# A change to a kernel

A Trainium2 kernel in raw Bass. Each change is traced through the code before it is run; then its result is given, and at the end why.

## The inputs

From the reference program:

~~~python
kernel_name = 'mk_conv_seq_d1_conv_nchw512_r2_243efe'
_drawn_inputs = setup_inputs
def setup_inputs(seed: int=0):
    np.random.seed(seed)
    _w = jnp.asarray
    def _rec_inputs():
        import jax
        import jax.numpy as jnp
        _gk = jax.random.key(seed)
        x = -9.26e-05 + 0.9999 * jax.random.normal(jax.random.fold_in(_gk, 1), (32, 256, 48, 48), jnp.float32)
        return x
    x = _rec_inputs()
    def _L0_conv_setup():
        import jax, jax.numpy as jnp
        import numpy as np
        G = 32
        EPS = 1e-05
        N_ITER = 10
        def isqrt_newton_schulz(A, num_iters):
            B, dim, _ = A.shape
            normA = jnp.linalg.norm(A.reshape(B, -1), axis=1)[:, None, None]
            Y = A / normA
            I = jnp.eye(dim, dtype=A.dtype)[None]
            Z = jnp.broadcast_to(I, A.shape)
            for _ in range(num_iters):
                T = 0.5 * (3.0 * I - Z @ Y)
                Y = Y @ T
                Z = T @ Z
            return Z / jnp.sqrt(normA)
        key = jax.random.key(seed)
        kx, kw, kb = jax.random.split(key, 3)
        x = jax.random.normal(kx, (32, 256, 48, 48), dtype=jnp.float32)
        weight1 = jnp.eye(G, dtype=jnp.float32)[None] + 0.01 * jax.random.normal(kw, (1, G, G), dtype=jnp.float32)
        bias1 = 0.01 * jax.random.normal(kb, (1, G, 1), dtype=jnp.float32)
        return {'x': x, 'weight1': weight1, 'bias1': bias1}
    _L0_conv_all = _L0_conv_setup()
    _L0_conv_in = {k: v for k, v in _L0_conv_all.items() if k in ('weight1', 'bias1')}
    del _L0_conv_all
    return {'x': x, 'L0_conv_weight1': _L0_conv_in['weight1'], 'L0_conv_bias1': _L0_conv_in['bias1']}
def setup_inputs(seed=0):
    import zlib
    import numpy as np
    out = dict(_drawn_inputs(seed))
    spreads = {}
    factors = {'L0_conv_bias1': 5.583}
    for name, (base, spread) in spreads.items():
        noise = np.random.default_rng([zlib.crc32(name.encode()), seed]).standard_normal(out[name].shape)
        drawn = base * np.exp(spread * noise) if base else spread * noise
        out[name] = jnp.asarray(drawn.astype(out[name].dtype))
    for name, factor in factors.items():
        out[name] = (out[name] * factor).astype(out[name].dtype)
    return out
~~~

## The kernel

This version passes the check below.

~~~python
from contextlib import ExitStack
import concourse.bass as bass
from concourse import mybir
FP32 = mybir.dt.float32
FP32R = mybir.dt.float32r
ALU = mybir.AluOpType
ACT = mybir.ActivationFunctionType
AX = mybir.AxisListType
IMAGES, CHANNELS, PIXELS = 32, 256, 48 * 48
G = 32
P = 128
BLOCKS = P // G
HALVES = CHANNELS // P
SAMPLES = CHANNELS // G * PIXELS
EPS = 1e-5
NEWTON = 10
PAIR = 2
PAIRS = IMAGES // PAIR
SLOTS = 8
PERIOD = SLOTS // PAIR
Q = PAIR * G
SHIFT_PIXELS = PIXELS // 2
PIECES = 3
PIECE = PIXELS // PIECES
IMAGE_PIECES = HALVES * PIECES
TILES = PIECE // G
TILE = G + 4
SHIFT_AT = 1
CENTRE_PARTS = 2
CENTRES = HALVES * CENTRE_PARTS
FILL = 2
BANK = 512
GATHER, NORM, NEXT_0 = 0, 1, 2
FOLD = NEXT_0 + 1 + 2 * (NEWTON - 1)
SPREAD = FOLD + 1
STEPS = SPREAD + 1
ASIDE = NEXT_0 + 8
EXTRA = [int(ASIDE <= t < ASIDE + 4) for t in range(STEPS)]
DVE_OPS = [m + e for m, e in zip([4, 5] + [1] * (STEPS - 3) + [2], EXTRA)]
DVE_TOTAL = sum(DVE_OPS)
PLACES = [1, 2] + list(range(4, STEPS + 2))
FLAT = PAIR * IMAGE_PIECES
STEP_AT = {place: t for t, place in enumerate(PLACES)}
assert PLACES[-1] == 2 * FLAT
def works(*places):
    return [[(w[0], *map(int, w[1:].split("."))) for w in place.split()] for place in places]
BULK = works("", "T1.0", "T1.1", "", "T1.2", "T1.3 T1.4",
             "T1.5", "T1.6", "T1.7", "T1.8", "T1.9 E0", "T1.10",
             "T1.11 T2.0", "T2.1", "T2.2", "T2.3", "T2.4", "T2.5",
             "T2.6", "T2.7", "T2.8", "T2.9", "E1", "T2.10 T2.11")
CENTRE_AT = (1, 2, 3, 4)
FILL_SCALAR = {(0, 0): [(2, "sum")], (0, 1): [(2, (0, 1))], (0, 2): [(2, (2, 3))], (0, 3): [(3, "sum")],
               (1, 0): [(3, (0,))], (1, 1): [(3, (1,))], (1, 2): [(3, (2,))], (1, 3): [(3, (3,))],
               (1, 4): [(4, "sum")], (1, 5): [(4, (0, 1))], (1, 6): [(4, (2,))], (1, 7): [(4, (3,)), (5, "sum")],
               (1, 10): [(5, (0, 1))], (1, 11): [(5, (2, 3))]}
FILL_SHIFT = {(0, 2): 1, (0, 7): 2, (1, 0): 3, (1, 5): 4, (1, 10): 5}
C_COV, C_REST, C_OUTER, C_NORM = 0, G, G + 4, 2 * G + 4
C_PRODUCT, C_NEXT, C_SPREAD, C_OFFSET = 0, G, 2 * Q, 0
def dve_after(step):
    return sum(DVE_OPS[:step + 1])
def dve_needed(step):
    return dve_after(step - 1) - EXTRA[step - 1]
def whiten(nc, x, weight, bias, out):
    x_v = x.rearrange("n (h p) a b -> n p h (a b)", h=HALVES)
    out_v = out.rearrange("n (h p) a b -> n p h (a b)", h=HALVES)
    ctx = ExitStack()
    with ctx:
        def sb(name, shape, dt=FP32):
            return ctx.enter_context(nc.sbuf_tensor(name, shape, dt))
        def pb(name, shape):
            return ctx.enter_context(nc.psum_tensor(name, shape, FP32))
        def sem(name):
            return ctx.enter_context(nc.semaphore(name))
        xs = [sb(f"image{i}", [P, HALVES, PIXELS]) for i in range(SLOTS)]
        xt = [sb(f"transposed{i}", [P, TILES, TILE]) for i in range(IMAGE_PIECES)]
        junk = sb("junk", [P, SHIFT_PIXELS], mybir.dt.bfloat16)
        eye = sb("eye", [P, P])
        eye_col = sb("eye_col", [P, G])
        mean_col = sb("mean_col", [P, G])
        shift_mat = sb("shift_mat", [P, P])
        blocks = sb("blocks", [P, BLOCKS, G])
        pick = sb("pick", [Q, PAIR, BLOCKS, G])
        eps_eye = sb("eps_eye", [Q, G])
        eye15 = sb("eye15", [Q, G])
        w_nat = sb("w_nat", [P, G])
        w_t = sb("w_t", [P, G])
        b_col = sb("b_col", [P, 1])
        shift_sum = sb("shift_sum", [P, 2])
        shift = sb("shift", [P, 2])
        stats = sb("stats", [P, 2, PAIR, G + 1])
        d_col = sb("d_col", [Q, 1])
        d_mask = sb("d_mask", [Q, PAIR])
        outer = sb("outer", [Q, G])
        cov = sb("cov", [Q, G])
        cov_sq = sb("cov_sq", [Q, G])
        col_all = sb("col", [P, 11])
        col = col_all[0:Q, :]
        yz = sb("yz", [Q, 2, G])
        t_mat = sb("t_mat", [Q, G])
        folded = sb("folded", [Q, BLOCKS, G])
        apply_w = sb("apply_w", [P, 2, PAIR, BLOCKS, G])
        y_bias = sb("y_bias", [P, 2, PAIR])
        credits = sb("credits", [P, 24])
        ROW, ROOT, RECIP, TWICE, HALF_RN, HALF_ROOT, RECIP2, QUOTIENT, RSQ = (col[:, i:i + 1] for i in range(9))
        cov_ps = pb("cov_ps", [P, 2, BANK])
        y_ps = pb("y_ps", [P, 2, 2, BANK])
        chain_ps = pb("chain_ps", [P, BANK])
        shift_ps = pb("shift_ps", [P, BANK])
        consts_in = sem("consts_in")
        first_in = sem("first_in")
        loaded = [[sem(f"loaded{i}_{h}") for h in range(HALVES)] for i in range(SLOTS)]
        stored = [[sem(f"stored{i}_{h}") for h in range(HALVES)] for i in range(SLOTS)]
        eye_ready = sem("eye_ready")
        setup_pool = sem("setup_pool")
        setup_dve = sem("setup_dve")
        shift_mat_ready = sem("shift_mat_ready")
        consts_ready = sem("consts_ready")
        summed = sem("summed")
        shift_ready = sem("shift_ready")
        shift_copied = sem("shift_copied")
        centred = sem("centred")
        transposed = sem("transposed")
        cov_done = sem("cov_done")
        cov_read = sem("cov_read")
        chain_pe = sem("chain_pe")
        chain_dve = sem("chain_dve")
        chain_act = sem("chain_act")
        y_done = sem("y_done")
        y_read = sem("y_read")
        block = ctx.enter_context(nc.Block())
        def exists(r, c):
            return not isinstance(r, int) or 0 <= c < PAIRS
        def image(r, c, i):
            return PAIR * PERIOD * r + PAIR * c + i
        def slot_of(c, i):
            return PAIR * (c % PERIOD) + i
        def later(c, i, d):
            return c + (i + d) // PAIR, (i + d) % PAIR
        def filling(r, c):
            return isinstance(r, int) and c < FILL
        def places(r, c):
            for f in range(FLAT):
                for m in range(2):
                    if f == 0 and m == 0:
                        t, pair = STEP_AT[2 * FLAT], c - 2
                    else:
                        t, pair = STEP_AT.get(2 * f + m), c - 1
                    yield f, m, t if exists(r, pair) else None, pair
        def output_at(c, f):
            pair, flat = (c - 2, f - 1) if f else (c - 3, FLAT - 1)
            return pair, flat // IMAGE_PIECES, flat % IMAGE_PIECES
        def phases(eng, phase):
            for c in range(PAIRS + 3):
                phase(0, c)
        def evenly(r, c):
            return isinstance(r, int) and c >= PAIRS
        def by_piece(r, c, i):
            return isinstance(r, int) and (c, i) == (PAIRS - 1, PAIR - 1)
        @block.sync
        def _(sp):
            for n in range(SLOTS):
                for h in range(HALVES):
                    a = 0
                    if n == h == 0:
                        a = SHIFT_PIXELS
                        sp.dma_start(xs[n][:, h, 0:a], x_v[n, :, h, 0:a]).then_inc(first_in, 16)
                    sp.dma_start(xs[n][:, h, a:], x_v[n, :, h, a:]).then_inc(loaded[n][h], 16)
                if n == PAIR - 1:
                    for b in range(BLOCKS):
                        sp.dma_start(w_nat[G * b:G * (b + 1), :], weight[0]).then_inc(consts_in, 16)
                        sp.dma_start(b_col[G * b:G * (b + 1), :], bias[0]).then_inc(consts_in, 16)
            for r in range(IMAGES // SLOTS - 1):
                for n in range(SLOTS):
                    for h in range(HALVES):
                        sp.wait_ge(stored[n][h], 16 * r + 16)
                        src = x_v[SLOTS * r + SLOTS + n, :, h, :]
                        sp.dma_start(xs[n][:, h, :], src).then_inc(loaded[n][h], 16)
        @block.gpsimd
        def _(pool):
            nc.gpsimd.memset(eye[:], 0.0).then_inc(setup_pool, 1)
            pool.wait_ge(setup_pool, 1)
            nc.gpsimd.affine_select(out=eye[:], in_=eye[:], compare_op=ALU.not_equal, fill=1.0, base=0,
                                    pattern=[[-1, P]], channel_multiplier=1).then_inc(eye_ready, 1)
        @block.scalar
        def _(act):
            def sum_shift(r, c, i):
                n = image(r, c, i)
                if isinstance(n, int) and n == 0:
                    act.wait_ge(first_in, 16)
                else:
                    act.wait_ge(loaded[slot_of(c, i)][0], 16 * (r + c // PERIOD) + 16)
                nc.scalar.activation(junk[:], xs[slot_of(c, i)][:, 0, 0:SHIFT_PIXELS], ACT.Identity,
                                     accum_out=shift_sum[:, i:i + 1]).then_inc(summed, 1)
            def centre(r, c, i, k):
                n = image(r, c, i)
                h, o = k // CENTRE_PARTS, k % CENTRE_PARTS * (PIXELS // CENTRE_PARTS)
                if k == 0:
                    act.wait_ge(shift_ready, n + 1)
                    nc.scalar.copy(shift[:, i:i + 1], shift_ps[:, 0:1]).then_inc(shift_copied, 1)
                    act.wait_ge(shift_copied, n + 1 + 1)
                part = xs[slot_of(c, i)][:, h, o:o + PIXELS // CENTRE_PARTS]
                if not (isinstance(n, int) and n == k == 0):
                    act.wait_ge(loaded[slot_of(c, i)][h], 16 * (r + c // PERIOD) + 16)
                nc.scalar.activation(part, part, ACT.Identity, bias=shift[:, i:i + 1]).then_inc(centred, 1)
            def output(r, c, i, q, even):
                m = IMAGE_PIECES * image(r, c, i) + q
                h, o = q // PIECES, q % PIECES * PIECE
                if i == 0 and q == 0:
                    act.wait_ge(chain_dve, DVE_TOTAL * (PERIOD * r + c) + DVE_TOTAL)
                act.wait_ge(y_done, m + 1)
                slot = xs[slot_of(c, i)]
                if even:
                    src = y_ps[:, q % 2, :, 0:PIECE // 2]
                    dst = slot[:, h, o:o + PIECE].rearrange("p (t s) -> p t s", t=2)
                else:
                    src = y_ps[:, q % 2].rearrange("p t s -> p (t s)")[:, 0:PIECE]
                    dst = slot[:, h, o:o + PIECE]
                nc.scalar.activation(dst, src, ACT.Identity,
                                     bias=y_bias[:, c % 2, i:i + 1]).then_inc(y_read, 1)
                if by_piece(r, c, i):
                    act.wait_ge(y_read, m + 1 + 2)
                    act.dma_start(out_v[image(r, c, i), :, h, o:o + PIECE], slot[:, h, o:o + PIECE]).then_inc(
                        stored[slot_of(c, i)][h], 16)
                elif q % PIECES == PIECES - 1:
                    act.wait_ge(y_read, m + 1 + 2)
                    n = image(r, c, i)
                    dst = out_v[n, :, h, :] if isinstance(n, int) else out_v[bass.ds(n, 1), :, h, :].rearrange("o p s -> p (o s)")
                    act.dma_start(dst, slot[:, h, :]).then_inc(stored[slot_of(c, i)][h], 16)
            def root(r, c, half):
                s = PERIOD * r + c
                if half:
                    act.wait_ge(chain_dve, DVE_TOTAL * s + dve_after(NORM))
                    nc.scalar.activation(HALF_ROOT, HALF_RN, ACT.Sqrt, scale=0.5).then_inc(chain_act, 1)
                else:
                    act.wait_ge(chain_pe, STEPS * s + NORM + 1)
                    nc.scalar.activation(ROOT, chain_ps[0:Q, C_NORM:C_NORM + 1], ACT.Sqrt).then_inc(chain_act, 1)
            def phase(r, c):
                for f in range(FLAT):
                    i, q = f // IMAGE_PIECES, f % IMAGE_PIECES
                    if f in (1, 2) and exists(r, c - 1):
                        root(r, c - 1, f == 2)
                    done = output_at(c, f)
                    if exists(r, done[0]):
                        output(r, *done, evenly(r, c))
                    ahead = later(c, i, 2)
                    if filling(r, c):
                        for n, what in FILL_SCALAR.get((c, f), []):
                            if what == "sum":
                                sum_shift(0, n // PAIR, n % PAIR)
                            else:
                                for k in what:
                                    centre(0, n // PAIR, n % PAIR, k)
                    elif exists(r, ahead[0]):
                        if q == 0:
                            sum_shift(r, *ahead)
                        for k, at in enumerate(CENTRE_AT):
                            if q == at:
                                centre(r, *ahead, k)
            for i in range(PAIR):
                sum_shift(0, 0, i)
                for k in range(CENTRES):
                    centre(0, 0, i, k)
            phases(act, phase)
            for n in range(SLOTS):
                for h in range(HALVES):
                    stores = IMAGES // SLOTS + (PIECES - 1 if n == SLOTS - 1 else 0)
                    act.wait_ge(stored[n][h], 16 * stores)
        @block.vector
        def _(dve):
            done = [0]
            def then(ins):
                done[0] += 1
                ins.then_inc(setup_dve, 1)
                dve.wait_ge(setup_dve, done[0])
            dve.wait_ge(eye_ready, 1)
            for b in range(BLOCKS):
                rows = slice(G * b, G * (b + 1))
                then(nc.vector.tensor_copy(eye_col[rows, :], eye[rows, rows]))
            for b in range(BLOCKS):
                then(nc.vector.tensor_scalar(shift_mat[:, G * b:G * (b + 1)], eye_col[:],
                                             -1.0 / (BLOCKS * SHIFT_PIXELS), None, ALU.mult))
            ahead = [shift_copied, shift_mat_ready] + [cov_read, y_read] * 2 + [cov_done] * IMAGE_PIECES
            for i, free in enumerate(ahead):
                nc.vector.memset(credits[:, i:i + 1], 0.0).then_inc(free, 1)
            for padded in (col_all, blocks):
                then(nc.vector.memset(padded[:], 0.0))
            for b in range(BLOCKS):
                then(nc.vector.memset(blocks[G * b:G * (b + 1), b, :], 1.0))
            for tiles in xt:
                then(nc.vector.memset(tiles[:, :, G:G + 1], 1.0))
            def transpose(r, c, i, k):
                q, part = k // 2, k % 2
                h, o = q // PIECES, q % PIECES
                a = PIECE // 2 * part
                of_half = PIECE * o + a
                if of_half % (PIXELS // CENTRE_PARTS) == 0:
                    dve.wait_ge(centred, CENTRES * image(r, c, i) + CENTRE_PARTS * h + of_half // (PIXELS // CENTRE_PARTS) + 1)
                if part == 0:
                    dve.wait_ge(cov_done, IMAGE_PIECES * image(r, c, i) + q + 1)
                dst = xt[q][:, TILES // 2 * part:TILES // 2 * (part + 1), 0:G]
                nc.vector.transpose(dst, xs[slot_of(c, i)][:, h, of_half:of_half + PIECE // 2]).then_inc(transposed, 1)
            def covariance_out(r, c, i):
                n = image(r, c, i)
                dve.wait_ge(cov_done, IMAGE_PIECES * (n + 1) + IMAGE_PIECES)
                nc.vector.tensor_copy(stats[:, c % 2, i, :], cov_ps[:, i, 0:G + 1]).then_inc(cov_read, 1)
            def diagonal(dst, src, n, rows, count):
                return nc.vector.tensor_tensor(
                    dst, src.unsqueeze(2).to_broadcast([rows, n, count, G]),
                    blocks[0:rows, 0:count, :].unsqueeze(1).to_broadcast([rows, n, count, G]), ALU.mult)
            def chain(r, c, t):
                s = PERIOD * r + c
                at = [dve_after(t - 1) if t else 0]
                dve.wait_ge(chain_pe, STEPS * s + t + 1)
                def link(ins):
                    at[0] += 1
                    ins.then_inc(chain_dve, 1)
                    dve.wait_ge(chain_dve, DVE_TOTAL * s + at[0])
                product = chain_ps[0:Q, C_PRODUCT:C_PRODUCT + G]
                following = chain_ps[0:Q, C_NEXT:C_NEXT + 2 * G].rearrange("p (m g) -> p m g", m=2)
                if t == GATHER:
                    link(nc.vector.tensor_copy(d_col[:], chain_ps[0:Q, C_REST:C_REST + 1]))
                    link(nc.vector.scalar_tensor_tensor(out=outer[:], in0=chain_ps[0:Q, C_OUTER:C_OUTER + G],
                                                        scalar=d_col[:, 0:1], in1=eps_eye[:],
                                                        op0=ALU.mult, op1=ALU.subtract))
                    link(nc.vector.scalar_tensor_tensor(out=cov[:], in0=chain_ps[0:Q, C_COV:C_COV + G], scalar=1.0,
                                                        in1=outer[:], op0=ALU.mult, op1=ALU.subtract))
                    link(nc.vector.scalar_tensor_tensor(out=cov_sq[:], in0=cov[:], scalar=1.0, in1=cov[:],
                                                        op0=ALU.mult, op1=ALU.mult, accum_out=ROW))
                elif t == NORM:
                    dve.wait_ge(chain_act, 2 * s + 1)
                    link(nc.vector.reciprocal(RECIP, ROOT))
                    link(nc.vector.scalar_tensor_tensor(out=TWICE, in0=chain_ps[0:Q, C_NORM:C_NORM + 1], scalar=RECIP,
                                                        in1=ROOT, op0=ALU.mult, op1=ALU.add))
                    link(nc.vector.reciprocal(HALF_RN, TWICE))
                    link(nc.vector.tensor_scalar(yz[:, 0, :], cov[:], HALF_RN, 2.0, ALU.mult, ALU.mult))
                    link(nc.vector.scalar_tensor_tensor(
                        out=yz[:, 1, :], in0=yz[:, 0, :], scalar=-0.5, in1=eye15[:], op0=ALU.mult, op1=ALU.add))
                elif t == NEXT_0:
                    link(nc.vector.tensor_copy(yz[:, 0, :], following[:, 0, :]))
                elif t < FOLD and (t - NEXT_0) % 2 == 1:
                    link(nc.vector.scalar_tensor_tensor(out=t_mat[:], in0=product, scalar=-0.5, in1=eye15[:],
                                                        op0=ALU.mult, op1=ALU.add))
                elif t < FOLD:
                    first = 1 if t == FOLD - 1 else 0
                    link(nc.vector.tensor_copy(yz[:, first:2], following[:, first:2]))
                elif t == FOLD:
                    link(nc.vector.tensor_scalar(
                        folded[:], chain_ps[0:Q, C_PRODUCT:C_PRODUCT + G].unsqueeze(1).to_broadcast([Q, BLOCKS, G]),
                        RSQ, None, ALU.mult))
                else:
                    if exists(r, c - 2):
                        dve.wait_ge(y_read, IMAGE_PIECES * image(r, c - 1, 0) + 2)
                    spread = chain_ps[:, C_SPREAD:C_SPREAD + PAIR * G].rearrange("p (i g) -> p i g", i=PAIR)
                    link(diagonal(apply_w[:, c % 2], spread, PAIR, P, BLOCKS))
                    link(nc.vector.tensor_scalar(y_bias[:, c % 2, :], chain_ps[:, C_OFFSET:C_OFFSET + PAIR], -1.0,
                                                 b_col[:, 0:1], ALU.mult, ALU.add))
                if t == ASIDE:
                    link(nc.vector.tensor_scalar(d_mask[:], blocks[0:Q, 0:PAIR, 0], d_col[:, 0:1], None, ALU.mult))
                elif t == ASIDE + 1:
                    dve.wait_ge(chain_act, 2 * s + 2)
                    link(nc.vector.reciprocal(RECIP2, HALF_ROOT))
                elif t == ASIDE + 2:
                    link(nc.vector.tensor_scalar(QUOTIENT, RECIP2, HALF_RN, 0.5, ALU.mult, ALU.mult))
                elif t == ASIDE + 3:
                    link(nc.vector.tensor_tensor(RSQ, QUOTIENT, HALF_ROOT, ALU.add))
            def phase(r, c):
                for f, m, t, pair in places(r, c):
                    if t is not None:
                        chain(r, pair, t)
                    for kind, n, *what in BULK[2 * f + m]:
                        target = later(c, 0, n)
                        if not exists(r, target[0]):
                            continue
                        if kind == "E":
                            covariance_out(r, *target)
                        else:
                            transpose(r, *target, *what)
            for k in range(2 * IMAGE_PIECES):
                transpose(0, 0, 0, k)
            then(nc.vector.tensor_scalar(mean_col[:], eye_col[:], 1.0 / SAMPLES, None, ALU.mult))
            then(nc.vector.tensor_scalar(eps_eye[:], eye_col[0:Q, :], EPS, None, ALU.mult))
            for b in range(BLOCKS):
                for i in range(PAIR):
                    then(nc.vector.tensor_copy(pick[:, i, b, :], eye[0:Q, G * i:G * (i + 1)]))
            then(nc.vector.tensor_scalar(eye15[:], eye_col[0:Q, :], 1.5, None, ALU.mult))
            dve.wait_ge(consts_in, 16 * 2 * BLOCKS)
            then(nc.vector.transpose(w_t[:], w_nat[:]))
            nc.vector.memset(credits[:, len(ahead):len(ahead) + 1], 0.0).then_inc(consts_ready, 1)
            phases(dve, phase)
        @block.tensor
        def _(pe):
            def shift_of(r, c, i):
                n = image(r, c, i)
                pe.wait_ge(summed, n + 1)
                pe.wait_ge(shift_copied, n + 1)
                nc.tensor.matmul(shift_ps[:, 0:1], shift_mat[:], shift_sum[:, i:i + 1],
                                 start=True, stop=True).then_inc(shift_ready, 1)
            def chain(r, c, t):
                s = PERIOD * r + c
                if t == GATHER:
                    pe.wait_ge(cov_read, PAIR * s + PAIR + 2)
                    if exists(r, c - 1):
                        pe.wait_ge(chain_dve, DVE_TOTAL * s)
                    for i in range(PAIR):
                        rows = slice(G * i, G * (i + 1))
                        sums = stats[:, c % 2, i, :]
                        nc.tensor.matmul(chain_ps[rows, C_COV:C_COV + G + 1], mean_col[:], sums, start=True, stop=True)
                        ins = nc.tensor.matmul(chain_ps[rows, C_OUTER:C_OUTER + G], sums[:, G:G + 1].to_broadcast([P, G]),
                                               mean_col[:], start=True, stop=True)
                    ins.then_inc(chain_pe, 1)
                    return
                pe.wait_ge(chain_dve, DVE_TOTAL * s + dve_needed(t))
                if t == NORM:
                    ins = nc.tensor.matmul(chain_ps[0:Q, C_NORM:C_NORM + 1], blocks[:, 0:PAIR, :].rearrange("p b g -> p (b g)"),
                                           col_all[:, 0:1], start=True, stop=True)
                elif t <= FOLD:
                    for i in range(PAIR):
                        rows = slice(G * i, G * (i + 1))
                        y, z, factor = yz[rows, 0, :], yz[rows, 1, :], t_mat[rows, :]
                        if t == NEXT_0:
                            ins = nc.tensor.matmul(chain_ps[rows, C_NEXT:C_NEXT + G], y, z, start=True, stop=True)
                        elif t == FOLD:
                            ins = nc.tensor.matmul(chain_ps[rows, C_PRODUCT:C_PRODUCT + G], z, w_t[rows, :], start=True, stop=True)
                        elif (t - NEXT_0) % 2 == 1:
                            ins = nc.tensor.matmul(chain_ps[rows, C_PRODUCT:C_PRODUCT + G], z, y, start=True, stop=True)
                        elif t == FOLD - 1:
                            ins = nc.tensor.matmul(chain_ps[rows, C_NEXT + G:C_NEXT + 2 * G], factor, z, start=True, stop=True)
                        else:
                            ins = nc.tensor.matmul(chain_ps[rows, C_NEXT:C_NEXT + 2 * G], factor,
                                                   yz[rows].rearrange("p m g -> p (m g)"), start=True, stop=True)
                else:
                    for i in range(PAIR):
                        at = C_SPREAD + G * i
                        nc.tensor.matmul(chain_ps[:, at:at + G], pick[:, i, :, :].rearrange("p b g -> p (b g)"),
                                         folded[:, 0, :], start=True, stop=True)
                    ins = nc.tensor.matmul(chain_ps[:, C_OFFSET:C_OFFSET + PAIR],
                                           folded[:].rearrange("p b g -> p (b g)"), d_mask[:],
                                           start=True, stop=True)
                ins.then_inc(chain_pe, 1)
            def covariance(r, c, i, q, part):
                n = image(r, c, i)
                if q == 0 and part == 0:
                    pe.wait_ge(cov_read, n + 1)
                pe.wait_ge(transposed, 2 * (IMAGE_PIECES * n + q) + 1 + part)
                for t in range(TILES // 2 * part, TILES // 2 * (part + 1)):
                    rows = slice(G * (t % BLOCKS), G * (t % BLOCKS + 1))
                    ins = nc.tensor.matmul(cov_ps[rows, i, 0:G + 1], xt[q][:, t, 0:G], xt[q][:, t, 0:G + 1],
                                           start=q == 0 and t < BLOCKS, stop=q == IMAGE_PIECES - 1 and t >= TILES - BLOCKS)
                if part == 1:
                    ins.then_inc(cov_done, 1)
            def output(r, c, i, q, part, even):
                if part == 0:
                    if i == 0 and q == 0:
                        pe.wait_ge(chain_dve, DVE_TOTAL * (PERIOD * r + c) + DVE_TOTAL)
                    pe.wait_ge(y_read, IMAGE_PIECES * image(r, c, i) + q + 1)
                h, o = q // PIECES, q % PIECES * PIECE
                bank = 1 - part
                a, z = BANK * bank, min(BANK * (bank + 1), PIECE)
                if even:
                    a, z = PIECE // 2 * bank, PIECE // 2 * (bank + 1)
                ins = nc.tensor.matmul(y_ps[:, q % 2, bank, 0:z - a], apply_w[:, c % 2, i, :, :].rearrange("p b g -> p (b g)"),
                                       xs[slot_of(c, i)][:, h, o + a:o + z], start=True, stop=True)
                if part == 1:
                    ins.then_inc(y_done, 1)
            def phase(r, c):
                for f, m, t, pair in places(r, c):
                    i, q = f // IMAGE_PIECES, f % IMAGE_PIECES
                    if exists(r, c):
                        covariance(r, c, i, q, m)
                    if m == 0 and filling(r, c) and (c, f) in FILL_SHIFT:
                        shift_of(0, FILL_SHIFT[c, f] // PAIR, FILL_SHIFT[c, f] % PAIR)
                    done = output_at(c, f)
                    if exists(r, done[0]):
                        output(r, *done, m, evenly(r, c))
                    if (c, f, m) == (1, 0, 0):
                        pe.wait_ge(consts_ready, 1)
                    if t is not None:
                        chain(r, pair, t)
                    ahead = later(c, i, 2)
                    if m == 1 and q == SHIFT_AT and exists(r, ahead[0]) and not filling(r, c):
                        shift_of(r, *ahead)
            pe.wait_ge(shift_mat_ready, 1)
            shift_of(0, 0, 0)
            phases(pe, phase)
def kernel(x, L0_conv_weight1, L0_conv_bias1):
    import numpy as np
    import concourse.bacc as bacc
    from concourse.bass_utils import run_bass_kernel_spmd
    nc = bacc.Bacc("TRN2", target_bir_lowering=False, num_devices=1)
    arrays = {"x": np.ascontiguousarray(x), "weight1": np.ascontiguousarray(L0_conv_weight1),
              "bias1": np.ascontiguousarray(L0_conv_bias1)}
    ins = [nc.dram_tensor(name, a.shape, mybir.dt.from_np(a.dtype), kind="ExternalInput").ap()
           for name, a in arrays.items()]
    out = nc.dram_tensor("y", arrays["x"].shape, FP32, kind="ExternalOutput").ap()
    whiten(nc, *ins, out)
    return run_bass_kernel_spmd(nc, [arrays], core_ids=[0]).results[0]["y"]
~~~

## The check

Each version is built for the chip and then run in the instruction-level simulator with its race detector on. The run must end, and the outputs must be finite and agree with the reference within bounds. A version can fail by a data race, a semaphore race, a deadlock, NaN or inf, wrong values, a read of memory that it has not written, or a refusal by the build. The simulator fills memory that was never written with NaN and refuses most reads of bytes that still belong to an earlier tile.

## Change 1, to the kernel above

~~~diff
--- before.py
+++ after.py
@@ -19,7 +19,7 @@
 SLOTS = 8
 PERIOD = SLOTS // PAIR
 Q = PAIR * G
-SHIFT_PIXELS = PIXELS // 2
+SHIFT_PIXELS = PIXELS // 8
 PIECES = 3
 PIECE = PIXELS // PIECES
 IMAGE_PIECES = HALVES * PIECES
@@ -162,7 +162,7 @@
                 for h in range(HALVES):
                     a = 0
                     if n == h == 0:
-                        a = SHIFT_PIXELS
+                        a = PIXELS // CENTRE_PARTS
                         sp.dma_start(xs[n][:, h, 0:a], x_v[n, :, h, 0:a]).then_inc(first_in, 16)
                     sp.dma_start(xs[n][:, h, a:], x_v[n, :, h, a:]).then_inc(loaded[n][h], 16)
                 if n == PAIR - 1:
@@ -437,17 +437,16 @@
                                            folded[:].rearrange("p b g -> p (b g)"), d_mask[:],
                                            start=True, stop=True)
                 ins.then_inc(chain_pe, 1)
-            def covariance(r, c, i, q, part):
+            def covariance(r, c, i, q):
                 n = image(r, c, i)
-                if q == 0 and part == 0:
+                if q == 0:
                     pe.wait_ge(cov_read, n + 1)
-                pe.wait_ge(transposed, 2 * (IMAGE_PIECES * n + q) + 1 + part)
-                for t in range(TILES // 2 * part, TILES // 2 * (part + 1)):
+                pe.wait_ge(transposed, 2 * (IMAGE_PIECES * n + q) + 2)
+                for t in range(TILES):
                     rows = slice(G * (t % BLOCKS), G * (t % BLOCKS + 1))
                     ins = nc.tensor.matmul(cov_ps[rows, i, 0:G + 1], xt[q][:, t, 0:G], xt[q][:, t, 0:G + 1],
                                            start=q == 0 and t < BLOCKS, stop=q == IMAGE_PIECES - 1 and t >= TILES - BLOCKS)
-                if part == 1:
-                    ins.then_inc(cov_done, 1)
+                ins.then_inc(cov_done, 1)
             def output(r, c, i, q, part, even):
                 if part == 0:
                     if i == 0 and q == 0:
@@ -465,13 +464,14 @@
             def phase(r, c):
                 for f, m, t, pair in places(r, c):
                     i, q = f // IMAGE_PIECES, f % IMAGE_PIECES
-                    if exists(r, c):
-                        covariance(r, c, i, q, m)
+                    if m == 0 and exists(r, c):
+                        covariance(r, c, i, q)
                     if m == 0 and filling(r, c) and (c, f) in FILL_SHIFT:
                         shift_of(0, FILL_SHIFT[c, f] // PAIR, FILL_SHIFT[c, f] % PAIR)
                     done = output_at(c, f)
-                    if exists(r, done[0]):
-                        output(r, *done, m, evenly(r, c))
+                    if m == 1 and exists(r, done[0]):
+                        output(r, *done, 0, evenly(r, c))
+                        output(r, *done, 1, evenly(r, c))
                     if (c, f, m) == (1, 0, 0):
                         pe.wait_ge(consts_ready, 1)
                     if t is not None:
~~~

### Trace

1. The diff, in order.
 - `SHIFT_PIXELS`: 1152 becomes 288. It touches `junk`, the `sum_shift` read, the scale of `shift_mat`, and (until the next hunk) the first DMA.
 - `a = PIXELS // CENTRE_PARTS`: the first DMA's split, semaphores `first_in` and `loaded[0][0]`.
 - `covariance`: loses `part` and issues 24 matmuls into `cov_ps[:, i]` after one wait on `transposed`; `cov_done` rises on the last.
 - PE `phase`: covariance only at m=0; both output parts (`y_ps`, two banks) at m=1.

2. First load. `a` = 2304 // 2 = 1152, the number it was before. `sum_shift` of image 0 waits `first_in` ≥ 16 and reads `[0:288]`, inside 0:1152. Image 0's centre k=0 skips the `loaded` wait and touches 0:1152, so had `a` followed `SHIFT_PIXELS` the bytes 288:1152 would be unguarded. The separate `a` prevents that. Centre k=1 reads 1152:2304 and waits `loaded[0][0]` ≥ 16. Ordered.

3. Does 288 stay consistent? `junk` is `[P, 288]`, and the activation input is 288 wide. `shift_mat` holds -1/(4*288), and summing four 32-channel blocks gives a mean over 1152 samples per channel of the group. Its error is about 0.03, larger than before. Any shift is legal algebraically: `stats` carries the remaining sum through the ones column, GATHER subtracts the outer product of the remaining mean, and `C_OFFSET` with `y_bias` removes it from the output. With d near 0.03, d² near 0.001 against variance 1 causes no cancellation. Values hold.

4. Whole covariance at m=0: can PE wait for transposes that DVE issues only after a chain step at the same or a later place? DVE runs `chain` before the `BULK` of a place, and `chain` waits on `chain_pe` from PE's same place, which follows covariance. So covariance at place p = 2f must need only `BULK` entries before p, when a chain step sits there.
 - Image (c,1), q=0, p=12: `T1.0`, `T1.1` at 1 and 2.
 - q=1, p=14: `T1.2`, `T1.3` at 4 and 5.
 - q=4, p=20: `T1.8`, `T1.9` at 9 and 10.
 - q=5, p=22: `T1.10`, `T1.11` at 11 and 12.
 - Image (c+1,0): `T2.0` to `T2.11` at 12 to 23 of phase c, used from place 0 of phase c+1. `T2.10 T2.11` at 23 precede it.
 Image 0 of the run has its 12 transposes before `phases`. The count is right: for n=0, q=0 the wait is 2, for n=1, q=5 it is 24; that is two increments per piece, all from DVE in order.

5. The reverse direction: transposes reuse `xt[q]` and wait `cov_done` ≥ 6n+q+1 with six credits, i.e. the previous image's piece q. PE now raises it at place 2q (image 0) or 12+2q (image 1), one place earlier than before. `T1.0` at 1 needs place 0; `T1.4` at 5 needs place 4; `T1.10` at 11 needs place 10. `T2.0` at 12 needs PE place 12, which precedes PE's chain there. `T2.2` at 14 needs place 14, `T2.8` at 20 needs place 20, and `T2.10` at 23 needs place 22. `E0` at 10 needs place 10, `E1` at 22 needs place 22. In each case PE's covariance comes before the chain that DVE has just consumed. One increment per piece remains, and TensorE matmuls complete in program order by the Trainium skill's page on TensorE, so the last matmul's increment covers all 24.

6. `cov_ps` reuse: `if q == 0: pe.wait_ge(cov_read, n + 1)` with two credits means image n-2 was copied. Image (c,0) at place 0 needs `E0` of phase c-1 at 10; image (c,1) at place 12 needs `E1` at 22 of c-1. Both earlier. Accumulation: `start` for q==0, t<4 goes to four different quadrants, and later matmuls carry no start. The Trainium skill's PSUM page scopes the bit clear to bank × quadrant, so interleaving outputs in other banks clears nothing.

7. Fill phases: phase 0 has no chain. ACT centres image 0 after `shift_of(0, 0, 0)`; PE passes covariance q=0..2 on image 0's ready transposes and reaches (0,2,0), shift of image 1. ACT then centres image 1. Shift of image 2 is at (0,7,0), behind covariance of image 1, q=1, which now needs `T1.3`. DVE issues `T1.3` at place 5, ahead of `T2.0` (place 12), the first to need image 2 centred. No cycle. Shift 3 at (1,0,0) follows image 2's q=0, needing `T2.0`, `T2.1`, which need centre k=0 of image 2, which needs shift 2 only. Shift 4 at (1,5,0): image 2's q=5, `T2.11` from phase 0. Shift 5 at (1,10,0): image 3's q=4, `T1.9` at place 10, issued before `E0`. Closed.

8. Output at m=1. `y_done` was raised by part 1 at m=1 and still is, so ACT's `output` at f waits for PE place 2f+1 as before. At f=1 ACT runs root (PE place 2), output (place 3), then centre k=0, which needs `shift_of` at place 3; PE issues output before `shift_of`, and ACT wants them in that order. Place 3 has no chain step. PE's part 0 wait, `y_read` ≥ 6·image+q+1 with two credits, needs the piece two earlier, read by ACT two f earlier. In phase 2, f=1 the value is 1, met by credit; for image 1, q=0 it is 7, i.e. five pieces read, done at f=5.
 Does delaying output delay something ACT must provide at m=0? NORM on DVE waits root at ACT f=1, which comes before ACT's f=1 output; ACT's f=0 output needs only PE place 1. Root half at f=2 waits NORM; ACT's f=1 work ahead of it needs place 3, reached after PE's chain at place 2 without DVE's NORM result. NEXT_0 is at place 4, so PE does not block first.

9. Operand reuse: flat 11 of pair c-3 now comes at place 1, after SPREAD for pair c-2 at place 0. DVE there writes `apply_w[:, (c-2) % 2]`; the output reads parity (c-3)%2. DVE's `y_read` wait covers pair c-4's last piece, emitted at phase c-1, f=0. No conflict. First output of a pair waits `DVE_TOTAL * s + DVE_TOTAL`; SPREAD precedes it at place 0. Banks: part 0 writes bank 1, part 1 bank 0 of `y_ps[:, q % 2]`; the previous reader was waited for, and ACT can be on the other pair of banks only.

10. Tail: c runs to 18; c=18, f=0, m=1 emits pair 15's flat 11. `evenly` gets the same c on PE and ACT, so 384/384 agrees from c=16. ACT's final store counts are unchanged.

11. Forecast: no fault found. The riskiest access is the whole-piece covariance at m=0; it closes on `BULK`, which puts both transposes of each piece at an earlier place, and the first-load split closes on `a = PIXELS // CENTRE_PARTS`.

Verdict before the run: it passes the check (chance of passing: 95 in 100).

### Result

The version passed the check. It also gave the right result on a Trainium2 chip.

## Why change 1 passed

A near version failed with a data race:

~~~text
RaceCondition: Single-core race (core 0)
READ(image0) without proper synchronization with prior op WRITE(image0) that updates loaded0_0 to 16, but this READ only waited on loaded0_0 >= 0. The prior op is SDMA packets on HWDGE queue of SP (qSPDynamicHW) engines 0,1,2,3,4,5,6,7,8,9,10,11,12,13,14,15 (#1 on engine 0).
Prior Instruction I-53 :  SP DMACopy out=[dt.float32@image0_set+288:[[4608, 128], [1, 2016]]] in=[dt.float32@x_set+288:[[2304, 128], [1, 2016]]] queue=qSPDynamicHW mode=Copy oob_is_err=True cce_op=AluOpType.bypass single_packet=False ant_dge_precooked=True  update:S[loaded0_0]+=16
[cut]
~~~

From that version to this one:

~~~diff
--- before.py
+++ after.py
@@ -163,5 +163,5 @@
                     a = 0
                     if n == h == 0:
-                        a = SHIFT_PIXELS
+                        a = PIXELS // CENTRE_PARTS
                         sp.dma_start(xs[n][:, h, 0:a], x_v[n, :, h, 0:a]).then_inc(first_in, 16)
                     sp.dma_start(xs[n][:, h, a:], x_v[n, :, h, a:]).then_inc(loaded[n][h], 16)
~~~

The easiest place to break is image 0's first load. `centre` skips its `loaded` wait when `n == k == 0`, so that activation, which reads and writes pixels 0:1152 of half 0, has only the `first_in` wait of `sum_shift`, earlier on the same engine. `a = PIXELS // CENTRE_PARTS` is 2304 // 2 = 1152, so `first_in` covers exactly those pixels. Centre k=1 waits for `loaded[0][0]`.

In the near version `a = SHIFT_PIXELS` is 288. Its second DMA starts at 288 and is 2016 long, as the message prints. The message, as far as it is printed here, does not name the reader. Likely it is that first `centre`, over 288:1152, since the read "only waited on loaded0_0 >= 0" and `sum_shift` stops at 288. In the kernel before the change `SHIFT_PIXELS` was itself 1152, which protected the same skip.

The rule comes from the code and the message, and the Trainium skill's DMA page agrees: a wait for the full semaphore count of the DMA that wrote its bytes orders a read after that DMA.

The merged covariance holds because `BULK` issues both transposes of a piece before PE's m=0 place for it, and `cov_done` still rises once per piece. The larger error of the smaller shift sample is removed by the remaining-mean terms in `chain`.

The trace in hindsight. Step 2 decided the first-load risk: it described the near version's fault, 288:1152 unguarded, before the message appeared. Steps 4, 5 and 7 decided the schedule. Recounted, `T1.10` and `T1.11` sit at 11 and 12 against covariance at place 22, `T2.10` at 23 follows the release at place 22, and shift 2 at (0,7,0) needs `T1.3`, issued at place 5.

The pass settles in the simulator that the whole-piece wait does not deadlock and that the smaller sample stays within bounds. The chip run also gave the right result. No step rested on left-out lines.

To carry over. When a constant that sized both a sample and a DMA split is reduced, find each reader that skips a wait because of the split, and check that the first DMA still covers that reader's whole range.
